# A change to a kernel

A Trainium2 kernel in raw Bass. Each change is traced through the code before it is run; then its result is given, and at the end why.

## The inputs

From the reference program:

~~~python
kernel_name = 'mk_decoder_preln_d1_seqx_r8_4acd30'
~~~

The reference program's inputs, by name, type and shape:

~~~text
x: float32 [32, 56, 256]
ctx_2048: float32 [32, 1500, 256]
mask_BxS2_ik0: int32 [32, 1500]
L0_attn_gamma: float32 [256]
L0_attn_Wq: float32 [256, 2048]
L0_attn_Wkv: float32 [256, 256]
L0_attn_Wo: float32 [2048, 256]
L0_xattn_Wq: float32 [256, 256]
L0_xattn_bq: float32 [256]
L0_xattn_Wk: float32 [256, 256]
L0_xattn_bk: float32 [256]
L0_xattn_Wv: float32 [256, 256]
L0_xattn_bv: float32 [256]
L0_xattn_Wo: float32 [256, 256]
L0_xattn_bo: float32 [256]
L0_xattn_ln_gamma: float32 [256]
L0_xattn_ln_beta: float32 [256]
L0_xattn_residual_scale: float32 []
L0_ffn_gate_w: float32 [1024, 256]
L0_ffn_gate_b: float32 [1024]
L0_ffn_val_w: float32 [1024, 256]
L0_ffn_val_b: float32 [1024]
L0_ffn_out_w: float32 [256, 1024]
L0_ffn_out_b: float32 [256]
~~~

## The kernel

This version passes the check below. Parts that the changes do not touch are left out, as marked.

~~~python
from contextlib import ExitStack
import numpy as np
import concourse.bass as bass
from concourse import mybir
from concourse.alu_op_type import AluOpType as ALU
F32 = mybir.dt.float32
F32R = mybir.dt.float32r
BF16 = mybir.dt.bfloat16
I32 = mybir.dt.int32
ACT = mybir.ActivationFunctionType
X = mybir.AxisListType.X
P = 128
BATCH, S, D = 32, 56, 256
T_CTX = 1500
DC = D // P
ROWS = 2 * S
PAIRS = BATCH // 2
AH, DH = 16, 128
XH, HD = 16, 16
HG, HJ = 4, 4
HR, HE = 4, 2
HID = 4 * D
EPS = 1e-5
GROUP = 4
GROUPS = BATCH // GROUP
GP = GROUP // 2
GR = GROUP * S
AU = AH // 2
SP = 64
RING = 3
TOTALS = (4, 8, 12)
N_EARLY = 8
N_LATE = 6
WEIGHTS_AT = 13
TILE = 125
CHUNK = 500
CT = CHUNK // TILE
BC = T_CTX // CHUNK
BT = T_CTX // TILE
PC = 2 * BC
PT = 2 * BT
QW = DC * HE * S
NT = PT // 2
# ... lines 44 to 49 stand in the diff
VW = 2 * HD
ROUND = 12582912.0
LIMIT_LO, LIMIT_HI = float(np.exp(-50.0)), float(np.exp(50.0))
def wait_apart(eng, sem, value, open_sem):
    if not isinstance(value, int):
        value = eng.to_reg(value)
    eng.wait_ge(open_sem, 1)
    eng.wait_ge(sem, value)
class Chain:
    def __init__(self, eng, sem, base=0):
        self.eng, self.sem, self.base, self.n = eng, sem, base, 0
    def inc(self, ins):
        self.n += 1
        ins.then_inc(self.sem, 1)
    def value(self):
        return self.base + self.n
    def wait(self):
        self.eng.wait_ge(self.sem, self.value())
    def __call__(self, ins):
        self.inc(ins)
        self.wait()
def block_a(nc, dram, keep, early):
    rows, queries, gate_q, val_q, out_q, w_scale = keep
    w_raw = early.raw
    ctx = ExitStack()
    with ctx:
        def sb(name, shape, dt=F32):
            return ctx.enter_context(nc.sbuf_tensor(name, shape, dt))
        def sem(name):
            return ctx.enter_context(nc.semaphore(name))
        w_q = sb("w_q", [P, DC, AH * DH])
        early.share(w_q[:, :, :].rearrange("p c n -> p (c n)"))
        w_kv = sb("w_kv", [P, DC, 2 * DH])
        w_oh = sb("w_oh", [P, AH, D], F32R)
        w_ol = sb("w_ol", [P, AH, D], F32R)
        w_xq = sb("w_xq", [P, DC, D])
        b_xq = sb("b_xq", [P, DC])
        gamma = sb("gamma", [P, DC])
        cos = sb("cos", [P, S])
        sin = sb("sin", [P, S])
        causal = sb("causal", [P, S])
        ident = sb("ident_a", [P, P])
        ones = sb("ones_a", [P, P])
# ... lines 93 to 104 left out
        normed = [sb(f"normed{n}", [ROWS, GP, D]) for n in range(2)]
        normed2 = sb("normed2", [ROWS, D])
        xnT = [sb(f"xnT{n}", [P, DC, GROUP, SP]) for n in range(2)]
        xn2T = sb("xn2T", [P, DC, ROWS])
        swapped = [sb(f"swapped{n}", [P, 2 * GR]) for n in range(4)]
        keyT = [sb(f"keyT{n}", [P, GROUP, S]) for n in range(2)]
        values = [sb(f"values{n}", [P, GP, DH]) for n in range(2)]
        qT = [sb(f"qT{n}", [P, AU, GROUP, 2, SP]) for n in range(2)]
        masked = sb("masked", [P, AU, 2, S])
        maxima = sb("maxima", [P, AU, 2])
        probs = sb("probs", [P, AU, 2, SP])
        sums = sb("sums", [P, AU, 2])
        probsT = [sb(f"probsT{n}", [P, AU // 2, 2, S]) for n in range(2)]
        outT_h = sb("outT_h", [P, AH, ROWS], F32R)
        outT_l = sb("outT_l", [P, AH, ROWS], F32R)
        unit_ps = [ctx.enter_context(nc.psum_tensor(f"unit_ps{n}", [P, 512], F32)) for n in range(RING)]
        score_ps = ctx.enter_context(nc.psum_tensor("a_score_ps", [P, 2, 512], F32))
        turn_ps = ctx.enter_context(nc.psum_tensor("turn_ps", [P, AU // 2, P], F32))
        out_ps = ctx.enter_context(nc.psum_tensor("out_ps", [P, 2, 512], F32))
        x_in = [sem(f"x_in{n}") for n in range(2)]
        early_zero = sem("early_zero")
        idle_set = sem("idle_set")
        early_w_in = sem("early_w_in")
        early_in = sem("early_in")
        early_ctx_in = [sem(f"early_ctx_in{n}") for n in range(2)]
        early_high = sem("early_high")
        early_w_high = sem("early_w_high")
        small_in = sem("small_in")
        small2_in = sem("small2_in")
        wkv_in = sem("wkv_in")
        wq_in = [sem(f"wq_in{n}") for n in range(4)]
        wo_in = sem("wo_in")
        raw_in = [sem(f"raw_in{n}") for n in range(3)]
        pads_set = sem("pads_set")
        ones_set = sem("ones_set")
        step_a = sem("step_a")
        w_sums = sem("w_sums")
        raw_used = sem("raw_used")
        var_ready = sem("var_ready")
        rstd_ready = sem("rstd_ready")
        normed_ready = sem("normed_ready")
        var2_ready = sem("var2_ready")
        rstd2_ready = sem("rstd2_ready")
        normed2_ready = sem("normed2_ready")
        unit_filled = sem("unit_filled")
        unit_free = [sem(f"unit_free{n}") for n in range(RING)]
        xnT_ready = sem("xnT_ready")
# ... lines 152 to 157 stand in the diff
        wo_high = sem("wo_high")
        wo_low = sem("wo_low")
        outT_high = sem("outT_high")
        v_ready = sem("v_ready")
        scores_done = sem("scores_done")
        scores_read = sem("scores_read")
        masked_ready = sem("masked_ready")
        exp_ready = sem("exp_ready")
        probs_ready_a = sem("probs_ready_a")
        probs_turned = sem("probs_turned")
        probsT_ready = sem("probsT_ready")
        pv_done = sem("pv_done")
        outT_ready = sem("outT_ready")
        xq_ready = sem("xq_ready")
        SMALL = 5
        SMALL2 = 2
        W = [(dram["ffn_gate_wT"], "(c p) n -> p c n", gate_q), (dram["ffn_val_wT"], "(c p) n -> p c n", val_q),
             (dram["ffn_out_wT"], "(c p) n -> p c n", out_q)]
        half = AU // 2
        units = [("norm", 0), ("kv", 0)] + [("q", 0, u) for u in range(half)] + [("norm", 1)]
        units += [("q", 0, u) for u in range(half, AU)] + [("kv", 1)]
        for p in range(PAIRS):
            g, j = divmod(p, GP)
            more = [("q", g + 1, AU // 2 * j + k) for k in range(AU // 2)] if g + 1 < GROUPS else []
            units += more[0:1]
            if p >= 2:
                units += [("xq", p - 2)]
            units += more[1:2]
            if j and g + 2 < GROUPS:
                units += [("norm", g + 2)]
            if p in TOTALS:
                units += [("total", TOTALS.index(p))]
            if p:
                units += [("y", p - 1)]
            units += more[2:4]
            if p:
                units += [("norm2", p - 1)]
            if j and g + 2 < GROUPS:
                units += [("kv", g + 2)]
# ... lines 197 to 202 stand in the diff
                   (14, 16, queries[:, :, :].rearrange("p c n -> p (c n)")[:, 8 * D:10 * D]))
        PLAIN = 2
        def out_part(w, n):
            return w[:, O_PARTS[n][0]:O_PARTS[n][1], :].rearrange("p h n -> p (h n)")
        def out_plain(k):
            return (gate_q, val_q)[k][:, :, :].rearrange("p c n -> p (c n)").bitcast(F32)[:, 0:AU * ROWS]\
                .rearrange("p (h s) -> p h s", h=AU)
        def wait_rotated(eng, r):
            if r < FRONT:
                eng.wait_ge(rot_ready, r + 1)
            else:
                eng.wait_ge(turned_ready, r + 1 - FRONT)
        def bank(name):
            return unit_ps[UNIT[name] % RING]
        def free(name):
            return unit_free[UNIT[name] % RING]
        block = ctx.enter_context(nc.Block())
        @block.sync
        def _(sp):
            x = dram["x"].rearrange("(n r) d -> r n d", r=ROWS)
            w = dram["attn_Wq"].rearrange("(c p) n -> p c n", p=P)
            sp.dma_start(rows[:, 0:2 * GP, :], x[:, 0:2 * GP, :]).then_inc(x_in[0], 16)
            for to, of in ((ident, dram["c_ident"]), (gamma, dram["attn_gamma"])):
                sp.dma_start(to[:, :], of).then_inc(small_in, 16)
            sp.dma_start(w_kv[:, :, :], dram["attn_Wkv"].rearrange("(c p) n -> p c n", p=P)).then_inc(wkv_in, 16)
            for to, of in ((cos, dram["c_cos"]), (sin, dram["c_sin"]), (causal, dram["c_causal"])):
                sp.dma_start(to[:, :], of).then_inc(small_in, 16)
            for n in range(4):
                sp.dma_start(w_q[:, :, 512 * n:512 * n + 512], w[:, :, 512 * n:512 * n + 512]).then_inc(wq_in[n], 16)
            sp.dma_start(rows[:, 2 * GP:PAIRS, :], x[:, 2 * GP:PAIRS, :]).then_inc(x_in[1], 16)
            for first, last, raw in O_PARTS:
                sp.dma_start(raw.rearrange("p (h n) -> p h n", n=D),
                             dram["attn_Wo"].rearrange("(h p) n -> p h n", p=P)[:, first:last, :]).then_inc(wo_in, 16)
            sp.dma_start(w_xq[:, :, :], dram["xattn_WqT"].rearrange("(c p) n -> p c n", p=P)).then_inc(small2_in, 16)
            sp.dma_start(b_xq[:, :], dram["xattn_bq"]).then_inc(small2_in, 16)
            for n, (src, how, _) in enumerate(W):
                if n:
                    sp.wait_ge(raw_used, n)
                else:
                    sp.wait_ge(wo_low, 1)
                    sp.wait_ge(unit_filled, UNIT[("y", PLAIN - 1)] + 1)
                c = src.shape[0] // P
                sp.dma_start(w_raw[:, :].rearrange("p (c n) -> p c n", c=c), src.rearrange(how, p=P))\
                  .then_inc(raw_in[n], 16)
                if n == 0:
                    sp.wait_ge(early_zero, 1)
                    for to, of in early.loads(dram):
                        sp.dma_start(to, of).then_inc(early_in, 16)
            sp.wait_ge(raw_used, 3)
            sp.dma_start(early.ring(0), context_chunk(dram, 0)).then_inc(early_ctx_in[0], 16)
            sp.wait_ge(unit_filled, UNIT[("q", GROUPS - 1, AU - 1)] + 1)
            for k, name in enumerate(("xattn_WkT", "xattn_WvT")):
                sp.dma_start(early.w_f[:, k, :, :], dram[name].rearrange("(c p) n -> p c n", p=P)).then_inc(early_w_in, 16)
            sp.dma_start(early.mask_i, dram["mask"]).then_inc(early_in, 16)
            sp.dma_start(early.ring(1), context_chunk(dram, 1)).then_inc(early_ctx_in[1], 16)
            sp.wait_ge(early_ctx_in[1], 16)
        @block.gpsimd
        def _(pool):
            nc.gpsimd.memset(early.idle[:, :], 0.0).then_inc(idle_set, 1)
            nc.gpsimd.memset(minus_half[:, :], -0.5).then_inc(ones_set, 1)
            for n in range(2):
                nc.gpsimd.memset(xnT[n][:, :, :, S:SP], 0.0).then_inc(pads_set, 1)
            for n in range(2):
                nc.gpsimd.memset(qT[n][:, :, :, :, S:SP], 0.0).then_inc(pads_set, 1)
            nc.gpsimd.memset(probs[:, :, :, S:SP], 0.0).then_inc(pads_set, 1)
            nc.gpsimd.memset(ones[:, :], 1.0).then_inc(ones_set, 1)
            nc.gpsimd.memset(early.b_v[:, :], 0.0).then_inc(early_zero, 1)
            pool.wait_ge(ones_set, 2)
            def sines(name):
                r = ROT[name]
                w = GR if name[0] == "kv" else 2 * GR
                pool.wait_ge(swap_ready, r + 1)
                nc.gpsimd.tensor_tensor(swapped[r % 4][:, 0:w].rearrange("p (n s) -> p n s", s=S),
                                        swapped[r % 4][:, 0:w].rearrange("p (n s) -> p n s", s=S),
# ... lines 277 to 283 stand in the diff
                    nc.gpsimd.tensor_tensor(dst, dst, swapped[r % 4][:, 0:GR], ALU.add).then_inc(turned_ready, 1)
                else:
                    dst = qT[g % 2][:, name[2], :, :, 0:S].rearrange("p b h s -> p h b s")
                    nc.gpsimd.tensor_tensor(dst, dst, swapped[r % 4][:, :].rearrange("p (h b s) -> p h b s", h=2, s=S),
                                            ALU.add).then_inc(turned_ready, 1)
            def power(p):
                pool.wait_ge(var2_ready, p + 1)
                nc.gpsimd.tensor_tensor(rstd2[:, p:p + 1], var_eps2[:, p:p + 1], minus_half[:, p:p + 1], ALU.pow)\
                  .then_inc(rstd2_ready, 1)
            def power1(g):
                at = slice(GP * g, GP * g + GP)
                pool.wait_ge(var_ready, g + 1)
                nc.gpsimd.tensor_tensor(rstd[:, at], var_eps[:, at], minus_half[:, at], ALU.pow).then_inc(rstd_ready, 1)
            power1(0)
            pool.wait_ge(small_in, 16 * SMALL)
            sines(("kv", 0))
# ... lines 300 to 313 stand in the diff
                if j and g + 3 < GROUPS:
                    power1(g + 3)
                if p:
                    power(p - 1)
                if p == PAIRS - 1:
                    pool.wait_ge(normed2_ready, p)
                    early.split_low(nc, pool, early_high)
                    early.spread_queries(nc, pool, queries)
                for name in more[2:4]:
                    sines(name)
                    rotated(name)
                if j and g + 2 < GROUPS:
                    sines(("kv", g + 2))
                    rotated(("kv", g + 2))
            power(PAIRS - 1)
        @block.vector
        def _(dve):
            chain = Chain(dve, step_a)
            def norm_stats(first, last):
                for p in range(first, last):
                    chain.inc(nc.vector.bn_stats(stats[:, p, :], rows[:, p, :]))
                chain.wait()
                for p in range(first, last):
                    chain.inc(nc.vector.bn_aggr(moments[:, p, :], stats[:, p, :]))
                chain.wait()
                nc.vector.tensor_scalar(var_eps[:, first:last], moments[:, first:last, 1], 1.0 + EPS, EPS * EPS,
                                        ALU.mult, ALU.add).then_inc(var_ready, 1)
            def norm_rows(g):
                dve.wait_ge(rstd_ready, g + 1)
                for k in range(GP):
                    p = GP * g + k
                    nc.vector.tensor_scalar(normed[g % 2][:, k, :], rows[:, p, :], moments[:, p, 0:1], rstd[:, p:p + 1],
                                            ALU.subtract, ALU.mult).then_inc(normed_ready, 1)
            def cosines(name):
                r, g = ROT[name], name[1]
                if name[0] == "kv":
                    dve.wait_ge(v_ready, g + 1)
                    nc.vector.tensor_tensor(keyT[g % 2][:, :, :], bank(name)[:, 0:GR].rearrange("p (b s) -> p b s", s=S),
                                            cos[:, :].unsqueeze(1).to_broadcast([P, GROUP, S]), ALU.mult).then_inc(cos_ready, 1)
                else:
                    dve.wait_ge(swap_ready, r + 1)
                    nc.vector.tensor_tensor(qT[g % 2][:, name[2], :, :, 0:S].rearrange("p b h s -> p h b s"),
                                            bank(name)[:, 0:2 * GR].rearrange("p (h b s) -> p h b s", h=2, s=S),
                                            cos[:, :].unsqueeze(1).unsqueeze(1).to_broadcast([P, 2, GROUP, S]),
                                            ALU.mult).then_inc(cos_ready, 1)
                dve.wait_ge(cos_ready, r + 1)
# ... lines 360 to 366 stand in the diff
                else:
                    dst = qT[g % 2][:, name[2], :, :, 0:S].rearrange("p b h s -> p h b s")
                    nc.vector.tensor_tensor(dst, dst, swapped[r % 4][:, :].rearrange("p (h b s) -> p h b s", h=2, s=S),
                                            ALU.add).then_inc(rot_ready, 1)
            def rotary(name):
                cosines(name)
                rotated(name)
            def out_low(p, k, b):
                dve.wait_ge(outT_high, 2 * (2 * (p - PLAIN) + k) + b + 1)
                nc.vector.tensor_tensor(outT_l[:, AU * k:AU * (k + 1), b * S:(b + 1) * S],
                                        out_ps[:, b, 0:AU * S].rearrange("p (h s) -> p h s", s=S),
                                        outT_h[:, AU * k:AU * (k + 1), b * S:(b + 1) * S].bitcast(F32),
                                        ALU.subtract).then_inc(outT_ready, 1)
            def out_weights(n):
                dve.wait_ge(wo_high, n + 1)
                nc.vector.tensor_tensor(out_part(w_ol, n), O_PARTS[n][2], out_part(w_oh, n).bitcast(F32), ALU.subtract)\
                  .then_inc(wo_low, 1)
            def less_max(p):
                dve.wait_ge(scores_done, p + 1)
                chain.inc(nc.vector.tensor_tensor(
                    masked[:, :, :, :].rearrange("p u b s -> p b u s"),
                    score_ps[:, :, 0:AU * S].rearrange("p b (u s) -> p b u s", s=S),
                    causal[:, :].unsqueeze(1).unsqueeze(1).to_broadcast([P, 2, AU, S]), ALU.add))
                chain.wait()
                nc.vector.sem_inc(scores_read, 1)
                chain(nc.vector.tensor_reduce(maxima[:, :, :], masked[:, :, :, :], X, ALU.max))
                nc.vector.tensor_tensor(masked[:, :, :, :], masked[:, :, :, :],
                                        maxima[:, :, :].unsqueeze(3).to_broadcast([P, AU, 2, S]),
                                        ALU.subtract).then_inc(masked_ready, 1)
            def normalise(p):
                dve.wait_ge(exp_ready, p + 1)
                chain(nc.vector.tensor_reduce(sums[:, :, :], probs[:, :, :, 0:S], X, ALU.add))
                chain(nc.vector.reciprocal(sums[:, :, :], sums[:, :, :]))
                nc.vector.tensor_tensor(probs[:, :, :, 0:S], probs[:, :, :, 0:S],
                                        sums[:, :, :].unsqueeze(3).to_broadcast([P, AU, 2, S]),
                                        ALU.mult).then_inc(probs_ready_a, 1)
            def residual(p):
                dve.wait_ge(unit_filled, UNIT[("y", p)] + 1)
                chain(nc.vector.tensor_tensor(rows[:, p, :], bank(("y", p))[0:ROWS, 0:D], rows[:, p, :], ALU.add))
                nc.vector.sem_inc(free(("y", p)), 1)
                chain(nc.vector.bn_stats(stats2[:, p, :], rows[:, p, :]))
                chain(nc.vector.bn_aggr(moments2[:, p, :], stats2[:, p, :]))
                nc.vector.tensor_scalar(var_eps2[:, p:p + 1], moments2[:, p, 1:2], EPS, None, ALU.add).then_inc(var2_ready, 1)
            def norm2_rows(p):
                dve.wait_ge(rstd2_ready, p + 1)
                nc.vector.tensor_scalar(normed2[:, :], rows[:, p, :], moments2[:, p, 0:1], rstd2[:, p:p + 1],
                                        ALU.subtract, ALU.mult).then_inc(normed2_ready, 1)
            def quantise(n, part):
                if part == 0:
                    dve.wait_ge(raw_in[n], 16)
                    nc.vector.tensor_reduce(w_sum[:, n:n + 1], w_raw[:, :], X, ALU.add, apply_absolute_value=True)\
                      .then_inc(w_sums, 1)
                elif part == 1:
                    name = ("total", n)
                    dve.wait_ge(unit_filled, UNIT[name] + 1)
                    chain(nc.vector.tensor_scalar(w_scale[:, n:n + 1], bank(name)[:, 0:1], 1.0 / (D * HID), 1e-5,
                                                  ALU.mult, ALU.max))
                    nc.vector.sem_inc(free(name), 1)
                    chain(nc.vector.reciprocal(w_inv[:, n:n + 1], w_scale[:, n:n + 1]))
                    chain.inc(nc.vector.tensor_scalar(w_raw[:, :], w_raw[:, :], w_inv[:, n:n + 1], ROUND, ALU.mult, ALU.add))
                elif part == 2:
                    chain.wait()
                    chain(nc.vector.tensor_scalar(w_raw[:, :], w_raw[:, :], -ROUND, -1.0, ALU.add, ALU.max))
                    nc.vector.tensor_scalar(W[n][2][:, :, :].rearrange("p c n -> p (c n)"), w_raw[:, :], 1.0, None, ALU.min)\
                      .then_inc(raw_used, 1)
            dve.wait_ge(x_in[0], 16)
            norm_stats(0, GP)
            norm_rows(0)
            dve.wait_ge(small_in, 16 * SMALL)
            dve.wait_ge(pads_set, 5)
            rotary(("kv", 0))
            norm_stats(GP, 2 * GP)
            cosines(("q", 0, 0))
            norm_rows(1)
# ... lines 441 to 459 stand in the diff
                if j == 0 and g + 2 < GROUPS:
                    norm_rows(g + 2)
                if j and g + 3 < GROUPS:
                    norm_stats(GP * (g + 3), GP * (g + 4))
                for n in range(3):
                    if p - TOTALS[n] in (-1, 0, 1):
                        quantise(n, p - TOTALS[n] + 1)
                for n in {1: (0,), 2: (1, 2)}.get(p, ()):
                    out_weights(n)
                if p:
                    residual(p - 1)
                for name in more[2:3]:
                    cosines(name)
                if p >= PLAIN:
                    out_low(p, 0, 0)
                    out_low(p, 0, 1)
                if p:
                    norm2_rows(p - 1)
                for name in more[3:4]:
                    cosines(name)
                if p >= PLAIN:
                    out_low(p, 1, 0)
                    out_low(p, 1, 1)
                if j and g + 2 < GROUPS:
                    cosines(("kv", g + 2))
                if p == PAIRS - 1:
                    early.set_up(nc, dve, chain, early_w_high, early_in)
            residual(PAIRS - 1)
            norm2_rows(PAIRS - 1)
        @block.scalar
        def _(act):
            def normed_out(g):
                name = ("norm", g)
                act.wait_ge(unit_filled, UNIT[name] + 1)
                for c in range(DC):
                    nc.scalar.activation(xnT[g % 2][:, c, :, 0:S],
                                         bank(name)[:, c * GR:(c + 1) * GR].rearrange("p (b s) -> p b s", s=S),
                                         ACT.Copy, scale=gamma[:, c:c + 1]).then_inc(xnT_ready, 1)
                act.wait_ge(xnT_ready, DC * (g + 1))
                nc.scalar.sem_inc(free(name), 1)
            def swap(name):
                r = ROT[name]
                w = GR if name[0] == "kv" else 2 * GR
# ... lines 503 to 505 left out
                nc.scalar.copy(swapped[r % 4][0:64, 0:w], bank(name)[64:128, 0:w])
                ins = nc.scalar.copy(swapped[r % 4][64:128, 0:w], bank(name)[0:64, 0:w])
                ins.then_inc(swap_ready, 1)
                if name[0] == "kv":
# ... lines 510 to 549 left out
            swap(("kv", 0))
            for u in range(AU):
                if u == half:
                    normed_out(1)
                swap(("q", 0, u))
            swap(("kv", 1))
            act.wait_ge(small2_in, 16 * SMALL2)
            for p in range(PAIRS):
                g, j = divmod(p, GP)
                more = [("q", g + 1, AU // 2 * j + k) for k in range(AU // 2)] if g + 1 < GROUPS else []
                for name in more[0:1]:
# ... lines 561 to 566 left out
                for name in more[1:2]:
# ... lines 568 to 573 left out
                for name in more[2:3]:
# ... lines 575 to 578 left out
                for name in more[3:4]:
# ... lines 580 to 584 left out
                if j and g + 2 < GROUPS:
                    swap(("kv", g + 2))
# ... lines 587 to 590 left out
        def _(pe):
# ... lines 592 to 596 left out
            def norm_turn(g):
                to = begin(("norm", g))
                pe.wait_ge(normed_ready, GP * (g + 1))
                for c in range(DC):
                    for k in range(GP):
# ... lines 602 to 605 left out
            def keys_values(g):
                to = begin(("kv", g))
                pe.wait_ge(xnT_ready, DC * (g + 1))
                for c in range(DC):
                    nc.tensor.matmul(to[:, 0:GR].rearrange("p (b s) -> p b s", s=S), w_kv[:, c, 0:DH],
                                     xnT[g % 2][:, c, :, 0:S], start=(c == 0), stop=(c == DC - 1))
                for k in range(GP):
                    for c in range(DC):
                        for b in range(2):
                            ins = nc.tensor.matmul(to[SP * b:SP * b + SP, D + k * DH:D + (k + 1) * DH],
                                                   xnT[g % 2][:, c, 2 * k + b, :], w_kv[:, c, DH:2 * DH],
                                                   start=(c == 0), stop=(c == DC - 1), skip_group_check=True)
                ins.then_inc(unit_filled, 1)
# ... lines 619 to 628 left out
            def scores(p):
                g, j = divmod(p, GP)
                wait_rotated(pe, ROT[("kv", g)])
                if p:
                    pe.wait_ge(scores_read, p)
                for u in range(AU):
                    wait_rotated(pe, ROT[("q", g, u)])
# ... lines 636 to 650 left out
            def out_heads(p, k):
                g, j = divmod(p, GP)
# ... lines 653 to 661 left out
            def out_rows(p):
# ... lines 663 to 671 left out
                else:
                    pe.wait_ge(wo_low, len(O_PARTS))
                    for h in range(AH):
                        for n, (x, w) in enumerate(((outT_h, w_oh), (outT_h, w_ol), (outT_l, w_oh))):
                            ins = nc.tensor.matmul(to[0:ROWS, 0:D], x[:, h, :], w[:, h, :], start=(h == 0 and n == 0),
                                                   stop=(h == AH - 1 and n == 2))
                ins.then_inc(unit_filled, 1)
            def norm2_turn(p):
                to = begin(("norm2", p))
                pe.wait_ge(normed2_ready, p + 1)
                for c in range(DC):
                    ins = nc.tensor.transpose(to[:, c * ROWS:(c + 1) * ROWS], normed2[:, c * P:(c + 1) * P],
                                              ident[0:ROWS, 0:ROWS])
                ins.then_inc(unit_filled, 1)
            def cross_q(p):
                to = begin(("xq", p))
                pe.wait_ge(small2_in, 16 * SMALL2)
                pe.wait_ge(xn2T_ready, p + 1)
                for n in range(DC):
                    for c in range(DC):
                        ins = nc.tensor.matmul(to[:, n * ROWS:(n + 1) * ROWS], w_xq[:, c, n * P:(n + 1) * P], xn2T[:, c, :],
                                               start=(c == 0), stop=(c == DC - 1))
                ins.then_inc(unit_filled, 1)
            def total(n):
                to = begin(("total", n))
                pe.wait_ge(ones_set, 2)
                pe.wait_ge(w_sums, n + 1)
                nc.tensor.matmul(to[:, 0:1], ones[:, :], w_sum[:, n:n + 1], start=True, stop=True).then_inc(unit_filled, 1)
            def spare(bank, n):
                keep_clock(nc, early.idle, bank, n)
            turn_bank = turn_ps[:, :, :].rearrange("p u n -> p (u n)")
            score_bank = score_ps[:, 0, :]
            pe.wait_ge(idle_set, 1)
            spare(turn_bank, 20)
            pe.wait_ge(small_in, 16 * SMALL)
            norm_turn(0)
            spare(turn_bank, 5)
            pe.wait_ge(wkv_in, 16)
            pe.wait_ge(pads_set, 5)
            keys_values(0)
            for u in range(AU):
                if u == half:
                    norm_turn(1)
# ... lines 715 to 725 stand in the diff
                    cross_q(p - 2)
                for u in more[1:2]:
                    heads_q(g + 1, u)
                if j and g + 2 < GROUPS:
                    norm_turn(g + 2)
                if p in TOTALS:
                    total(TOTALS.index(p))
                if p:
                    out_rows(p - 1)
                if p == 0:
                    for u in more[2:4]:
                        heads_q(g + 1, u)
                if p == 0:
                    spare(turn_bank, 6)
                turn(p, 0)
                for u in more[2:3] if p else ():
                    heads_q(g + 1, u)
                if p == 0 or not more:
                    spare(score_bank, 2)
                out_heads(p, 0)
                turn(p, 1)
                for u in more[3:4] if p else ():
                    heads_q(g + 1, u)
                if p == 0 or not more:
                    spare(score_bank, 4)
                out_heads(p, 1)
                if p == PAIRS - 1:
                    spare(score_bank, 3)
                if p:
                    norm2_turn(p - 1)
                if j and g + 2 < GROUPS:
                    keys_values(g + 2)
            spare(score_bank, 2)
            cross_q(PAIRS - 2)
            out_rows(PAIRS - 1)
            spare(score_bank, 10)
            norm2_turn(PAIRS - 1)
            spare(score_bank, 2)
            cross_q(PAIRS - 1)
            spare(score_bank, 4)
def context_chunk(dram, x):
    c = x % BC
    return dram["ctxT"][x // BC].rearrange("(k p) t -> p k t", p=P)[:, :, c * CHUNK:(c + 1) * CHUNK]
# ... lines 769 to 771 left out
class Early:
# ... lines 773 to 814 left out
    def spread_queries(self, nc, pool, queries):
        for n in range(2):
            for k in range(DC):
                nc.gpsimd.tensor_tensor(
                    self.spread[n][:, k, :, :],
                    queries[:, k, n * S:(n + 1) * S].unsqueeze(1).to_broadcast([P, HE, S]),
                    self.head_of[:, :].unsqueeze(2).to_broadcast([P, HE, S]), ALU.mult)
    def set_up(self, nc, dve, chain, w_high, loaded):
# ... lines 823 to 827 left out
        chain(nc.vector.tensor_scalar(self.top[:, :, :], self.mask_i, 0.5, LIMIT_HI, ALU.is_gt, ALU.mult))
        chain.inc(nc.vector.tensor_scalar(self.top[:, :, :], self.top[:, :, :], LIMIT_LO, None, ALU.add))
        chain(nc.vector.tensor_scalar(self.res[:, :], self.res[:, :], 0.0, 0.3, ALU.max, ALU.min))
        chain.inc(nc.vector.tensor_scalar(self.b_xo[:, :], self.b_xo[:, :], self.res[:, 0:1], None, ALU.mult))
def block_b(nc, dram, out, keep, early):
    rows, queries, gate_q, val_q, out_q, w_scale = keep
    ctx = ExitStack()
    with ctx:
        def sb(name, shape, dt=F32):
            return ctx.enter_context(nc.sbuf_tensor(name, shape, dt))
        def sem(name):
            return ctx.enter_context(nc.semaphore(name))
# ... lines 840 to 953 left out
        def _(pool):
# ... lines 955 to 964 left out
            def spread_queries(n, r):
                for k in range(DC):
                    nc.gpsimd.tensor_tensor(
                        spread[r][:, k, :, :],
                        queries[:, k, n * S:(n + 1) * S].unsqueeze(1).to_broadcast([P, HE, S]),
                        head_of[:, :].unsqueeze(2).to_broadcast([P, HE, S]), ALU.mult).then_inc(spread_ready, 1)
# ... lines 971 to 1006 left out
        def _(act):
# ... lines 1008 to 1025 left out
            def body(i, first, last):
                for t in range(NT):
                    c, half = divmod(t, 2)
                    x = PC * i + c
                    exp_twin(i, t, not first or t >= 2)
                    if half == 0:
# ... lines 1032 to 1036 left out
                    if not first and t in GATES:
                        gate_tanh(i - 1, GATES.index(t))
# ... lines 1039 to 1049 left out
        def _(dve):
# ... lines 1051 to 1055 left out
            def limit(i, t, half):
                dve.wait_ge(exps_ready, NT * i + t + 1)
                tile = exps[t % 2][:, half, :, :].rearrange("p r n -> p (r n)")
                n, at = 2 * i + t // BN, 2 * (t % BN) + half
                nc.vector.tensor_scalar(tile, tile, LIMIT_LO, top[:, n, at:at + 1], ALU.max, ALU.min)\
                  .then_inc(probs_ready, 1)
            def read_sums(i, k):
# ... lines 1063 to 1065 left out
                chain.inc(nc.vector.tensor_scalar(totals[:, k, :, :], odd, part[:, 0:1], None, ALU.mult))
                chain(nc.vector.tensor_scalar(sums[:, k, :, :], odd, part[:, 1:2], None, ALU.mult))
                chain.inc(nc.vector.scalar_tensor_tensor(totals[:, k, :, :], even, part[:, 1:2], totals[:, k, :, :],
                                                         ALU.mult, ALU.add))
                chain(nc.vector.scalar_tensor_tensor(sums[:, k, :, :], even, part[:, 0:1], sums[:, k, :, :],
                                                     ALU.mult, ALU.add))
                nc.vector.sem_inc(sums_read, 1)
                assert chain.n == READS
            def divide(p, k):
# ... lines 1075 to 1078 left out
                chain(nc.vector.tensor_tensor(sums[:, k, :, :], sums[:, k, :, :], totals[:, k, :, :], ALU.mult))
                assert READS + chain.n == DIVS
                nc.vector.tensor_tensor(heads[:, :, k, :], sums[:, k, :, :],
                                        b_v[:, :].unsqueeze(2).to_broadcast([P, HG // 2, S]), ALU.add)\
# ... lines 1083 to 1085 left out
            def tail_steps(p, first):
# ... lines 1087 to 1092 left out
                def project():
                    side(p, 0)
                    nc.vector.scalar_tensor_tensor(delta[:, :], side_ps[0:ROWS, 0:D], res[:, 0:1], b_xo[:, :],
                                                   ALU.mult, ALU.add).then_inc(side_read, 1)
                    dve.wait_ge(side_read, SIDES * p + 1)
                    moments_of(delta[:, :])
                def add_delta():
                    chain(nc.vector.scalar_tensor_tensor(delta[:, :], delta[:, :], moments[:, 0:1], ln_gamma[:, :],
                                                         ALU.subtract, ALU.mult))
                    dve.wait_ge(rstd_ready, 2 * p + 1)
                    dve.wait_ge(rows_ready, p + 1)
                    nc.vector.scalar_tensor_tensor(x3[:, :], delta[:, :], rstd[:, 0:1], rows[:, p, :],
                                                   ALU.mult, ALU.add).then_inc(x3_ready, 1)
# ... lines 1106 to 1109 left out
                def quantise(k, src, dst):
                    chain(nc.vector.tensor_scalar(src, src, quant[:, k:k + 1], ROUND, ALU.mult, ALU.add))
                    nc.vector.tensor_scalar(dst, src, -ROUND, None, ALU.add).then_inc(xq_ready if k == 0 else hq_ready, 1)
                def quantise_rows():
                    dve.wait_ge(rstd_ready, 2 * p + 2)
                    chain.wait()
                    chain(nc.vector.tensor_scalar(amax[:, 0:1], spread3[:, :], rstd[:, 0:1], 1e-5, ALU.mult, ALU.max))
                    chain(nc.vector.reciprocal(quant[:, 0:1], amax[:, 0:1]))
                    chain(nc.vector.tensor_scalar(quant[:, 0:1], quant[:, 0:1], 127.0, rstd[:, 0:1], ALU.mult, ALU.mult))
                    quantise(0, z3[:, :], xq[:, :])
                    for n in range(2):
                        chain.inc(nc.vector.tensor_scalar(dequant[:, n:n + 1], amax[:, 0:1], 1.0 / 127.0,
                                                          w_scale[0:ROWS, n:n + 1], ALU.mult, ALU.mult))
                def quantise_hidden():
                    chain(nc.vector.tensor_reduce(amax[:, 1:2], hidden[:, :], X, ALU.max, apply_absolute_value=True))
                    chain(nc.vector.tensor_scalar(amax[:, 1:2], amax[:, 1:2], 1e-5, 1.0 / 127.0, ALU.max, ALU.mult))
                    chain(nc.vector.reciprocal(quant[:, 1:2], amax[:, 1:2]))
                    quantise(1, hidden[:, :], hq[:, :])
                    chain.inc(nc.vector.tensor_scalar(dequant[:, 2:3], amax[:, 1:2], w_scale[0:ROWS, 2:3], None, ALU.mult))
# ... lines 1129 to 1132 left out
                def gates(k):
                    side(p, 2 + k)
                    chain.wait()
                    nc.vector.scalar_tensor_tensor(gate[:, 512 * k:512 * k + 512], up_ps(p, 2 + k), dequant[:, 0:1],
                                                   gate_b[:, 512 * k:512 * k + 512], ALU.mult, ALU.add)\
# ... lines 1138 to 1140 left out
                def values_(k):
                    side(p, 4 + k)
                    chain.inc(nc.vector.scalar_tensor_tensor(
                        hidden[:, 512 * k:512 * k + 512], up_ps(p, 4 + k), dequant[:, 1:2],
                        val_b[:, 512 * k:512 * k + 512], ALU.mult, ALU.add))
                    chain.wait()
                    nc.vector.sem_inc(side_read, 1)
                def silu(k):
                    h = slice(512 * k, 512 * k + 512)
                    dve.wait_ge(sig_ready, 2 * p + k + 1)
                    chain(nc.vector.scalar_tensor_tensor(sig[:, h], sig[:, h], 1.0, gate[:, h], ALU.add, ALU.mult))
                    chain(nc.vector.scalar_tensor_tensor(hidden[:, h], sig[:, h], 0.5, hidden[:, h], ALU.mult, ALU.mult))
# ... lines 1153 to 1156 left out
                def finish():
# ... lines 1158 to 1162 left out
                    nc.vector.scalar_tensor_tensor(y_out[:, :], side_ps[0:ROWS, 0:D], dequant[:, 2:3], x3_bias[:, :],
                                                   ALU.mult, ALU.add).then_inc(out_ready, 1)
# ... lines 1165 to 1172 left out
            def body(i, first, last):
                tail = {} if first else tail_steps(i - 1, False)
                for t in range(NT):
                    c, half = divmod(t, 2)
# ... lines 1177 to 1189 left out
                    for q in range(2) if half == 1 and not (last and c == PC - 1) else ():
# ... lines 1191 to 1193 left out
                    if half == 0 and t in tail and t in AFTER:
# ... lines 1195 to 1204 left out
            for half in range(2):
                limit(LAST, NT - 1, half)
# ... lines 1207 to 1211 left out
        def _(pe):
            def piece(x, p, r, cold=False):
# ... lines 1214 to 1219 left out
                if p < 2:
                    terms = [(w_h, high), (w_h, low), (w_l, high)]
                    for n, (w, part) in enumerate(terms):
# ... lines 1223 to 1226 left out
                else:
                    terms = [(high, w_h), (high, w_l), (low, w_h)]
                    for q in range(2):
                        at = (2 * (p - 2) + q) * TILE
                        for n, (part, w) in enumerate(terms):
# ... lines 1232 to 1236 left out
            def scores(i, t, warm):
# ... lines 1238 to 1244 left out
                for half in range(2):
                    for k in range(DC):
                        for r in range(HR):
                            to = half * QW + k * HE * S
                            ins = nc.tensor.matmul(
                                score_ps[0:TILE, r, to:to + HE * S],
                                keys[c % 2][32 * r:32 * r + 32, k, (at + half) * TILE:(at + half + 1) * TILE],
# ... lines 1252 to 1257 left out
            def add_up(i, t, warm):
# ... lines 1259 to 1263 left out
                for half in range(2):
                    pe.wait_ge(probs_ready, 2 * (NT * i + t) + half + 1)
                    for g in range(HG):
                        for h in range(HJ):
                            k, r, e = (HJ * g + h) // (HR * HE), (HJ * g + h) // HE % HR, h % HE
                            col = (k * HE + e) * S
                            ins = nc.tensor.matmul(
                                sum_ps[32 * h:32 * h + VW, g, :], value_and_ones(c % 2, at + half, HJ * g + h),
                                exps[t % 2][:, half, r, col:col + S],
                                start=(t % BN == 0 and half == 0 and g == 0),
                                stop=(t % BN == BN - 1 and half == 1), skip_group_check=True)
# ... lines 1275 to 1318 left out
            def body(i, first, last):
                tail = {} if first else tail_steps(i - 1)
                for t in range(NT):
                    c, half = divmod(t, 2)
# ... lines 1323 to 1325 left out
                    if not (last and c == PC - 1):
                        for p in (2 * half, 2 * half + 1):
# ... lines 1328 to 1371 left out
def constants():
    inv_freq = (1.0 / np.float32(10000.0) ** (np.arange(0, DH, 2, dtype=np.float32) / np.float32(DH))).astype(np.float32)
    angle = np.arange(S, dtype=np.float32)[:, None] * inv_freq[None, :]
    cos, sin = np.cos(angle).astype(np.float32).T, np.sin(angle).astype(np.float32).T
    row = np.arange(P)
    pos = np.arange(P) % SP
    return {
# ... lines 1379 to 1381 left out
        "c_sin": np.concatenate([-sin, sin], 0),
# ... lines 1383 to 1415 left out
~~~

## The check

Each version is built for the chip and then run in the instruction-level simulator with its race detector on. The run must end, and the outputs must be finite and agree with the reference within bounds. A version can fail by a data race, a semaphore race, a deadlock, NaN or inf, wrong values, a read of memory that it has not written, or a refusal by the build. The simulator fills memory that was never written with NaN and refuses most reads of bytes that still belong to an earlier tile.

## Change 1, to the kernel above

~~~diff
--- before.py
+++ after.py
@@ -44,6 +44,7 @@
 BN = BT // 2
 GATES = (7, 8)
 AFTER = (2, 5)
+BOTH = (1, 3, 5)
 SWAP = [(n + HD) % (2 * HD) for n in range(2 * HD)]
 READS = 4
 DIVS = 7
@@ -152,6 +153,7 @@
         xn2T_ready = sem("xn2T_ready")
         swap_ready = sem("swap_ready")
         sin_ready = sem("sin_ready")
+        own_sin_ready = sem("own_sin_ready")
         cos_ready = sem("cos_ready")
         rot_ready = sem("rot_ready")
         turned_ready = sem("turned_ready")
@@ -197,6 +199,8 @@
         units += [("xq", PAIRS - 2), ("y", PAIRS - 1), ("norm2", PAIRS - 1), ("xq", PAIRS - 1)]
         UNIT = {name: n for n, name in enumerate(units)}
         ROT = {name: n for n, name in enumerate([name for name in units if name[0] in ("kv", "q")])}
+        by_pool = [name for name in ROT if not (name[0:2] == ("q", 0) and name[2] in BOTH)]
+        SINES = {name: n + 1 for n, name in enumerate(by_pool)}
         FRONT = AU + 2
         O_PARTS = ((0, 8, w_raw[:, :]),
                    (8, 14, queries[:, :, :].rearrange("p c n -> p (c n)")[:, D:7 * D]),
@@ -277,7 +281,7 @@
                                         sin[:, :].unsqueeze(1).to_broadcast([P, w // S, S]), ALU.mult).then_inc(sin_ready, 1)
             def rotated(name):
                 r, g = ROT[name], name[1]
-                pool.wait_ge(sin_ready, r + 1)
+                pool.wait_ge(sin_ready, SINES[name])
                 pool.wait_ge(cos_ready, r + 1)
                 if name[0] == "kv":
                     dst = keyT[g % 2][:, :, :].rearrange("p b s -> p (b s)")
@@ -300,14 +304,19 @@
             power1(1)
             pool.wait_ge(normed_ready, 2 * GP)
             for u in range(AU):
-                sines(("q", 0, u))
-                if u == half - 1:
-                    power1(2)
+                if u not in BOTH:
+                    if u >= 2:
+                        pool.wait_ge(rot_ready, ROT[("q", 0, u - 2)] + 1)
+                    sines(("q", 0, u))
             sines(("kv", 1))
             for p in range(PAIRS):
                 g, j = divmod(p, GP)
                 more = [("q", g + 1, AU // 2 * j + k) for k in range(AU // 2)] if g + 1 < GROUPS else []
-                for name in more[0:2]:
+                for name in more[0:1]:
+                    sines(name)
+                if p == 0:
+                    power1(2)
+                for name in more[1:2]:
                     sines(name)
                 for name in more[0:2]:
                     rotated(name)
@@ -360,7 +369,13 @@
                 nc.vector.sem_inc(free(name), 1)
             def rotated(name):
                 r, g = ROT[name], name[1]
-                dve.wait_ge(sin_ready, r + 1)
+                if name[0] == "q" and name[2] in BOTH:
+                    by_row = swapped[r % 4][:, :].rearrange("p (n s) -> p n s", s=S)
+                    nc.vector.tensor_tensor(by_row, by_row, sin[:, :].unsqueeze(1).to_broadcast([P, 2 * GROUP, S]),
+                                            ALU.mult).then_inc(own_sin_ready, 1)
+                    dve.wait_ge(own_sin_ready, BOTH.index(name[2]) + 1)
+                else:
+                    dve.wait_ge(sin_ready, SINES[name])
                 if name[0] == "kv":
                     dst = keyT[g % 2][:, :, :].rearrange("p b s -> p (b s)")
                     nc.vector.tensor_tensor(dst, dst, swapped[r % 4][:, 0:GR], ALU.add).then_inc(rot_ready, 1)
@@ -441,19 +456,21 @@
             for u in range(1, half):
                 cosines(("q", 0, u))
                 rotated(("q", 0, u - 1))
-            dve.wait_ge(x_in[1], 16)
-            norm_stats(2 * GP, 3 * GP)
             for u in range(half, AU):
                 cosines(("q", 0, u))
                 rotated(("q", 0, u - 1))
             rotated(("q", 0, AU - 1))
-            rotary(("kv", 1))
             for p in range(PAIRS):
                 g, j = divmod(p, GP)
                 more = [("q", g + 1, AU // 2 * j + k) for k in range(AU // 2)] if g + 1 < GROUPS else []
                 less_max(p)
+                if p == 0:
+                    rotary(("kv", 1))
                 for name in more[0:1]:
                     cosines(name)
+                if p == 0:
+                    dve.wait_ge(x_in[1], 16)
+                    norm_stats(2 * GP, 3 * GP)
                 normalise(p)
                 for name in more[1:2]:
                     cosines(name)
@@ -715,11 +732,12 @@
                 if u % 2 == 0:
                     pe.wait_ge(wq_in[u // 2], 16)
                 heads_q(0, u)
-            keys_values(1)
             for p in range(PAIRS):
                 g, j = divmod(p, GP)
                 more = [AU // 2 * j + k for k in range(AU // 2)] if g + 1 < GROUPS else []
                 scores(p)
+                if p == 0:
+                    keys_values(1)
                 for u in more[0:1]:
                     heads_q(g + 1, u)
                 if p >= 2:
~~~

### Trace

1. The diff, hunk by hunk.
- `BOTH = (1, 3, 5)` is a new constant.
- `own_sin_ready` is one more semaphore in block_a.
- `by_pool` and `SINES` number the units whose sine product stays on Pool.
- Pool `rotated` waits on `SINES[name]` instead of `r + 1`.
- Pool prologue: sines for u outside BOTH, with a `rot_ready` wait for u >= 2; `power1(2)` moves into p == 0 between `more[0:1]` and `more[1:2]`.
- Vector `rotated`: for BOTH units it multiplies `swapped[r % 4]` by `sin` itself.
- Vector prologue: `norm_stats(2 * GP, 3 * GP)` and `rotary(("kv", 1))` move into p == 0.
- PE: `keys_values(1)` moves behind `scores(0)`.

2. ROT numbering. `units` starts norm0, kv0, q0..q3, norm1, q4..q7, kv1. So AU = 8, half = 4. ROT: kv0=0, (q,0,u)=u+1, kv1=9, then (q,1,0)=10. FRONT = 10, so `rot_ready` counts r = 0..9 and `turned_ready` starts at r = 10. SINES: kv0=1, q0=2, q2=3, q4=4, q6=5, q7=6, kv1=7, (q,1,0)=8.

3. Does Pool issue in SINES order? kv0, then u = 0, 2, 4, 6, 7, then kv1, then more. `by_pool` follows `ROT` order, which follows `units`. The order agrees, provided later sines do too: more[0:1], more[1:2], more[2:4], kv(g+2), the same as `units`. Only Pool increments `sin_ready`.

4. Does `name[2] in BOTH` in vector `rotated` catch units of g > 0? Vector calls `rotated` only in the prologue for g = 0 and through `rotary` for kv0 and kv1; for the q units the printed loop calls only `cosines`. `name[0] == "q"` guards the kv names, which have no third element. In `by_pool`, `name[0:2] == ("q", 0)` is False for ("kv", 0), so `name[2]` is never evaluated. BOTH.index gives 0, 1, 2, so waits of 1, 2, 3 match the own increments in order.

5. Vector's own sine multiply reads and writes `swapped[r % 4]`, for r = 2, 4, 6. Who orders it behind ScalarE's swap? `cosines(("q", 0, u))` waits `swap_ready >= r + 1` before `rotated`, on the same engine. For u = 1: cosines(1) then rotated(1) after cosines(2). `sin` was loaded under `small_in` 80, which vector waits on before `rotary(kv0)`. The in-place multiply followed by the add has a wait on `own_sin_ready` between. The add also reads `dst` from cosines, closed by `dve.wait_ge(cos_ready, r + 1)` there. Both inputs are [P, ...] from partition 0.

6. Overwrites of `swapped`. Swap r reuses slot r % 4 after r - 4. Lines 503 to 505 hold ScalarE's wait and are left out; the printed lines show that vector's `rotated` of r - 4 increments `rot_ready`, so a wait on rotated r - 4 covers both forms. That helper is `wait_rotated`, whose counts do not change. If the left-out wait used `sin_ready` it would have appeared in the diff; the add is the last reader in either case.

7. Pool's `wait_ge(rot_ready, ROT[("q",0,u-2)] + 1)`: u=2 waits 2, u=4 waits 4, u=6 waits 6, u=7 waits 7. rotated(q0) on vector needs SINES 2, done by Pool before. u=6 needs rot 6, meaning q4 rotated, which needs sines(q4), issued earlier. u=7 needs rot 7, meaning rotated(q5), which is vector's own and needs cosines(q6) before it: that needs swap q6 and `swap_ready` 8. Swap of r = 7 needs r = 3, q2, rotated. No cycle. Does u=7 need anything of sines(q6)? It comes before on Pool. Closed.

8. Then Pool `sines(("kv", 1))` waits `swap_ready` 10. In the new PE order keys_values(1) follows scores(0). scores(0) waits rot_ready for kv0 and q0..q7, up to 9. rotated(q7) on vector needs SINES 6. These do not need kv1. ScalarE runs swap(kv,1) before its p = 0 work; it waits for PE's kv1, which waits for scores(0). Scores(0) needs nothing that ScalarE does from swap(kv,1) on. `keys_values(1)` begins by `begin(("kv", 1))` on ring bank UNIT 11 % 3 = 2; UNIT: norm0 0, kv0 1, q0..q3 2..5, norm1 6, q4..q7 7..10, kv1 11. The bank's previous user is unit 8, q5, freed by vector's cosines. Ring order remains the units order, since scores writes `score_ps`. `unit_filled` order is also unchanged.

9. Vector at p = 0: less_max(0) waits scores_done 1, then `rotary(("kv", 1))` waits `v_ready` g + 1 = 2 and sin_ready 7. v_ready comes from ScalarE's swap(kv,1). ScalarE waits on `unit_filled`, PE fills after scores(0). less_max needs only scores. Acyclic. Inside less_max the last subtract increments `masked_ready`; ScalarE's exp(0) comes after swap(kv1), and `more[0:1]` swap of (q,1,0), r = 10, slot 2, whose previous is r = 6 (q5), rotated. Fine.

10. Does the exp on ScalarE, or something before it, wait on things vector does later? In p = 0 ScalarE: swap (q,1,0), exp presumably (561 to 566 left out), swap (q,1,1). (q,1,0) on PE: `heads_q(1, 0)` unit 12, bank 0, previous unit 9 = q6, freed. Vector's `cosines((q,1,0))` follows rotary. (q,1,1) unit 13, bank 1, previous q7. Next (q,1,2): p = 0, j = 0, p == 0 has no y, norm: unit 14, bank 2, previous kv1, freed by cosines(kv1). swap r = 13 needs slot 1, previous r = 9 = kv1, done by rotary. r = 12 slot 0, previous r = 8, q7. All early enough.

11. xnT dependencies: heads_q(1, 0) needs xnT[1], from normed_out(1), on ScalarE at u == half. keys_values(1) reads xnT[1] too, and normed_out(2) fills xnT[0] at p = 1. Readers of xnT[0] are kv0 and q(0, u), all filled before. xnT[1] is rewritten for g = 3 at p = 3, far behind kv1.

12. Pool's power1(2) waits `var_ready` 3, which vector issues in norm_stats(2*GP, 3*GP) at p = 0 after cosines((q,1,0)). Before it on Pool: sines(kv1) needs swap 10, and sines((q,1,0)) needs swap 11. Vector before norm_stats: less_max, rotary(kv1) needing sin_ready 7, cosines(q,1,0) needing swap 11. No wait on anything Pool does after power1(2). `var_ready` order is g = 0, 1, 2; norm_stats(g + 3) at j odd, p = 1, gives the fourth. norm_rows(2) at p = 0, j = 0 waits rstd_ready 3 in the vector text after normalise(0) and cosines(more[1:2]). Pool reaches power1(2) after sines of more[0]. Pool's next waits, sines(more[1]), do not stand before it.

13. norm_rows(2) writes normed[0]; its readers, norm_turn(0), have finished, as vector passed less_max(0). `chain` in norm_stats: the chain counts simply follow issue order on vector. Lines 93 to 104 with stats are unaltered. `rows` for pairs 2*GP onward comes under x_in[1], waited before norm_stats. Residual(0) and later reads come afterwards. Are other readers of rows[2*GP:] before that wait? norm_rows(2) is later. `power1(2)` reads var_eps columns 4 and 5 after the var_ready wait, and minus_half after ones_set.

14. The `chain` gaps: does a `chain.inc` go open across moved code? less_max ends with a non-chain increment on `masked_ready`. After it, rotary touches other buffers. normalise starts with waits of its own. Formerly less_max was followed by cosines as well.

15. What did the Pool's old order protect? Previously vector `rotated` r implied sines r and all before complete. Now, with BOTH units on vector, Pool may lag: is a wait on `sin_ready` used elsewhere? Only the two `rotated`. Pool's `rotated(name)` for r >= 10 writes qT[g % 2], or keyT[g % 2] for a kv unit, and reads swapped after `sin_ready` SINES[name] and cos_ready. Swapped r = 10 slot 2 was used by r = 2 and 6, vector's own, completed before swap r = 10 by the ScalarE wait. Pool writes qT[g % 2] pad memsets waited by pads_set 5 in vector.

16. keyT[1] is written at rotary(kv1) in p = 0; its reader scores(2) waits `wait_rotated(pe, 9)`, rot_ready 10. Is the `rot_ready` count order kept? Vector: kv0, q0..q7, kv1. Yes. `values[1]` is written by ScalarE in the swap and read by out_heads(2). That wait sits in 653 to 661, left out, presumably on `v_ready`.

17. PSUM: keys_values(1) writes bank 2 of the ring while vector's less_max reads score_ps. Different banks. Vector cosines(kv1) and ScalarE's reads of the same bank: vector waits v_ready 2, after the ScalarE reads. For q units `swap_ready` separates them. Unchanged.

18. Hidden waits before keys_values(1): PE's `scores(0)` waits `rot_ready` 9; vector's rotated(q7) needs sines(q7), which waits rot 7. Vector issues rotated(q5) after cosines(q6), needing unit 9 and swap 8. Then cosines(q7) needs swap 9, with slot 0 freed by r = 4, q3. PE's q7 unit 10, bank 1, previous unit 7 = q4, freed by cosines(q4). No loop. Semaphore count: one extra name; block_a lists about sixty-five, below the 256 on the core, of which some are reserved.

19. Race detector on Pool's extra rot_ready wait: `rot_ready` is only incremented by vector in order, so every wait is met by fixed increments. `own_sin_ready` has one writer and one waiter. In DVE text, the multiply for u = 1 writes `swapped[2]` while Pool may run sines(q2) on `swapped[3]`, disjoint. Vector's write after ScalarE's two copies: the first copy has no increment, but the second's completion follows it on one FIFO queue, and Pool's read relied on the same signal.

20. Weighing. Every moved wait traces to an earlier increment, the ring order stays with `units`, and the counts of `sin_ready` agree. The riskiest new access is vector's in-place multiply of `swapped[r % 4]`, closed by `dve.wait_ge(swap_ready, r + 1)` in `cosines` and by `own_sin_ready` before the add. The remaining doubt lies in the left-out waits of `swap`. The forecast is a pass.

Verdict before the run: it passes the check (chance of passing: 85 in 100).

### Result

The version passed the check. It also gave the right result on a Trainium2 chip.

## Why change 1 passed

A near version failed with a semaphore race:

~~~text
SemaphoreRace: DVE (I-540) waits for semaphore $139 sin_ready >= 3, which can be met by Pool (I-116) (incremented it to 3) and also by DVE (I-538) (incremented it to 4): on hardware the wait may pass after either.
~~~

From that version to this one:

~~~diff
--- before.py
+++ after.py
@@ -154,4 +154,5 @@
         swap_ready = sem("swap_ready")
         sin_ready = sem("sin_ready")
+        own_sin_ready = sem("own_sin_ready")
         cos_ready = sem("cos_ready")
         rot_ready = sem("rot_ready")
@@ -199,4 +200,6 @@
         UNIT = {name: n for n, name in enumerate(units)}
         ROT = {name: n for n, name in enumerate([name for name in units if name[0] in ("kv", "q")])}
+        by_pool = [name for name in ROT if not (name[0:2] == ("q", 0) and name[2] in BOTH)]
+        SINES = {name: n + 1 for n, name in enumerate(by_pool)}
         FRONT = AU + 2
         O_PARTS = ((0, 8, w_raw[:, :]),
@@ -274,6 +277,4 @@
                 w = GR if name[0] == "kv" else 2 * GR
                 pool.wait_ge(swap_ready, r + 1)
-                if r == ROT[("kv", 1)]:
-                    pool.wait_ge(sin_ready, r)
                 nc.gpsimd.tensor_tensor(swapped[r % 4][:, 0:w].rearrange("p (n s) -> p n s", s=S),
                                         swapped[r % 4][:, 0:w].rearrange("p (n s) -> p n s", s=S),
@@ -281,5 +282,5 @@
             def rotated(name):
                 r, g = ROT[name], name[1]
-                pool.wait_ge(sin_ready, r + 1)
+                pool.wait_ge(sin_ready, SINES[name])
                 pool.wait_ge(cos_ready, r + 1)
                 if name[0] == "kv":
@@ -370,9 +371,10 @@
                 r, g = ROT[name], name[1]
                 if name[0] == "q" and name[2] in BOTH:
-                    dve.wait_ge(sin_ready, r)
                     by_row = swapped[r % 4][:, :].rearrange("p (n s) -> p n s", s=S)
                     nc.vector.tensor_tensor(by_row, by_row, sin[:, :].unsqueeze(1).to_broadcast([P, 2 * GROUP, S]),
-                                            ALU.mult).then_inc(sin_ready, 1)
-                dve.wait_ge(sin_ready, r + 1)
+                                            ALU.mult).then_inc(own_sin_ready, 1)
+                    dve.wait_ge(own_sin_ready, BOTH.index(name[2]) + 1)
+                else:
+                    dve.wait_ge(sin_ready, SINES[name])
                 if name[0] == "kv":
                     dst = keyT[g % 2][:, :, :].rearrange("p b s -> p (b s)")
~~~

The easiest place to break is the count on which the vector engine waits before its add. Two engines now make sine products, and the rule, shown by the message, is that a wait must not be satisfiable by an increment it did not count, unless that increment is ordered after the wait or after the increments that the wait counted. The code keeps them apart. Pool alone increments `sin_ready`, in the order of `SINES` (kv0 = 1, q0 = 2, q2 = 3, q4 = 4, q6 = 5, q7 = 6, kv1 = 7). The vector engine's products for u = 1, 3, 5 go to `own_sin_ready`, whose waits are 1, 2, 3.

The near version used `.then_inc(sin_ready, 1)` on the vector multiply, then `dve.wait_ge(sin_ready, r + 1)`. For (q, 0, 1), r = 2, so that wait is for 3, the only vector wait on `sin_ready` for 3, and is I-540. Pool's sine of q2 needs only `rot_ready` 2, which q0's add gives, and `swap_ready` 4, which ScalarE gives, so nothing orders it against the vector multiply for q1. In the reported run Pool's I-116 made the count 3 and the vector's I-538 made it 4. The wait could therefore pass while the multiply that the add reads was unfinished. `dve.wait_ge(own_sin_ready, BOTH.index(name[2]) + 1)` can be met only by that multiply.

The moved `keys_values(1)`, `rotary(("kv", 1))` and `power1(2)` form no wait cycle in the printed lines.

The trace in hindsight. The forecast was right. Steps 3 and 4 decided it, with step 19: one incrementing engine per semaphore, counts matching issue order.

Step 18 is false in "block_a lists about sixty-five": the printed list, arrays expanded, gives 58 with `own_sin_ready`, which still fits in the 256 on the core, of which some are reserved.

Step 6 rested on left-out lines and a guess that the ScalarE wait in `swap` is `wait_rotated`; step 10 leaned on it for slot reuse. Step 16 presumed the `v_ready` wait in `out_heads`. The clean run, in the simulator and with the right result on the chip, settles the doubt about those waits for this version.

To carry over. When part of a producer's work moves to a second engine, check that each counting semaphore still has one incrementing engine, with every increment on a compute instruction, or that every increment a wait does not count is ordered after the wait or after the increments it counts, and renumber every wait by the order of the increments.
